# A change to a kernel

A Trainium2 kernel in raw Bass. Each change is traced through the code before it is run; then its result is given, and at the end why.

## The inputs

From the reference program:

~~~python
kernel_name = 'mk_decoder_postln_d1_seqx_r2_33f22c'
~~~

The reference program's inputs, by name, type and shape:

~~~text
x: float32 [8, 100, 512]
ctx_1024: float32 [8, 722, 512]
L0_attn_key: float32 [1024, 4, 512]
L0_attn_value: float32 [1024, 4, 512]
L0_attn_u_w: float32 [1024, 512]
L0_attn_u_b: float32 [1024]
L0_attn_v_w: float32 [1024, 512]
L0_attn_v_b: float32 [1024]
L0_attn_o_w: float32 [512, 1024]
L0_attn_o_b: float32 [512]
L0_attn_pos: float32 [8, 1023]
L0_attn_zero: float32 [8, 1]
L0_attn_neg: float32 [8, 1023]
L0_xattn_Wq: float32 [512, 512]
L0_xattn_bq: float32 [512]
L0_xattn_Wk: float32 [512, 512]
L0_xattn_bk: float32 [512]
L0_xattn_Wv: float32 [512, 512]
L0_xattn_bv: float32 [512]
L0_xattn_Wo: float32 [512, 512]
L0_xattn_bo: float32 [512]
L0_ffn_W1: float32 [8, 2048, 512]
L0_ffn_W2: float32 [8, 512, 2048]
L0_ffn_Wr: float32 [8, 512]
~~~

## The kernel

This version passes the check below. Parts that the changes do not touch are left out, as marked.

~~~python
import numpy as np
import concourse.bass as bass
from concourse import mybir
F32 = mybir.dt.float32
F32R = mybir.dt.float32r
I32 = mybir.dt.int32
ALU = mybir.AluOpType
ACT = mybir.ActivationFunctionType
AX = mybir.AxisListType.X
P = 128
N, L, D = 8, 100, 512
T = N * L
HT = T // 2
KD = D // P
TILES = -(-T // P)
FULL = T // P
LAST = T - FULL * P
F1 = 2 * D
MH = F1 // P
BS = P // N
AH, AD = 16, 32
HB = AH * L // 2
G4 = AH // 4
E, DFF = 8, 2048
CAP = 256
CT = CAP // P
PASSES = -(-T // CAP)
BLOCKS = PASSES * E
RING = 4
EPS = 1e-5
MASKED = -1e30
V0, U0, U1, V1, O0, O1, WK, CTX0, CTX1, WQ, WV, WO = range(12)
FIRST = 12
ORDER = [(1, 0), (1, 1), (2, 0), (1, 2), (2, 1), (1, 3), (2, 2), (2, 3)]
PER = len(ORDER)
W1_PIECE = [ORDER.index((1, q)) for q in range(4)]
W2_PIECE = [ORDER.index((2, q)) for q in range(4)]
EXTRA = 2
def rows(t):
    return min(P, T - t * P)
def decoder_layer(nc, x_tok, x_feat, pieces, ffn_pieces, u_b, v_b, o_b, mix_taps, bq, bk, bv_bo,
                  router_w, out):
    routed = nc.dram_tensor("routed", (BLOCKS * CAP, D), F32, kind="Internal").ap()
    expert_out = nc.dram_tensor("expert_out", (BLOCKS * CAP, D), F32, kind="Internal").ap()
    top = [-(-nc.sbuf_base // 64) * 64]
    def sb(name, shape, dt=F32, offset=None):
        if offset is None:
            offset = top[0]
            top[0] += -(-int(np.prod(shape[1:])) * 4 // 32) * 32
        return nc.alloc_sbuf_tensor_at(name, list(shape), dt, offset=offset)
    FEAT = KD * T * 4
# ... lines 52 to 54 left out
    region_a = top[0]
    xf_hi = sb("xf_hi", [P, KD, T], F32R)
    xf_lo = sb("xf_lo", [P, KD, T], F32R)
    region_b = top[0]
    gated0_hi = sb("gated0_hi", [P, KD, T], F32R)
    gated0_lo = sb("gated0_lo", [P, KD, T], F32R)
    region_c = top[0]
    u_feat = sb("u_feat", [P, KD, T])
    v_tok = sb("v_tok", [P, TILES, 512])
    x = sb("x", [P, TILES, D])
    gated1_hi = sb("gated1_hi", [P, KD, T], F32R, region_a)
    gated1_lo = sb("gated1_lo", [P, KD, T], F32R, region_a + FEAT)
    k_feat = sb("k_feat", [P, KD, T], F32, region_a)
    q_feat = sb("q_feat", [P, KD, T], F32, region_a + FEAT)
    x2_feat = sb("x2_feat", [P, KD, T], F32, region_a)
    squares = sb("squares", [P, KD, T], F32, region_b)
    probs = sb("probs", [L, 2, AH * L], F32, region_b)
    probs_t = sb("probs_t", [L, 2, 2, HB], F32, region_b + 2 * AH * L * 4)
    x_f = sb("x_f", [P, KD, T], F32, region_c)
    x1_hi = sb("x1_hi", [P, KD, T], F32R, region_c)
    x1_lo = sb("x1_lo", [P, KD, T], F32R, region_c + FEAT)
    att_hi = sb("att_hi", [P, KD, T], F32R, region_c)
    att_lo = sb("att_lo", [P, KD, T], F32R, region_c + FEAT)
    moe_top = [region_a]
    def sb_moe(name, shape, dt=F32):
        o = moe_top[0]
        moe_top[0] += int(np.prod(shape[1:])) * 4
        assert moe_top[0] <= region_c
        return sb(name, shape, dt, o)
# ... lines 84 to 96 left out
    v_att = sb("v_att", [L, 2, D], F32, mix_at)
    o_bias = sb("o_bias", [P, D])
    ident = sb("ident", [P, P])
    ones = sb("ones", [P, P])
    before = sb("before", [P, P])
    scale_row = sb("scale_row", [P, T])
    scale_col = sb("scale_col", [P, TILES])
    causal = sb("causal", [L, L])
    zeros = sb("zeros", [P, D])
# ... lines 106 to 128 left out
    def sb_router(name, shape):
        o = router_top[0]
        router_top[0] += -(-int(np.prod(shape[1:])) * 4 // 32) * 32
        assert router_top[0] <= region_c + 2 * FEAT
        return sb(name, shape, F32, o)
# ... lines 134 to 144 left out
    over2 = sb_router("over2", S3)
    gt = sb_router("gt", [P, TILES, E * E])
    eq = sb_router("eq", [P, TILES, E * E])
    r_col = sb_router("r_col", [P, TILES])
    r_col2 = sb_router("r_col2", [P, TILES])
    m_col = sb_router("m_col", [P, 4])
    bank = nc.alloc_psum_tensor("bank", [P, 8, 512], F32)
    def sem(name):
        return nc.alloc_semaphore(name)
    x_in, small_in, bias2_in = sem("x_in"), sem("small_in"), sem("bias2_in")
    xt_in = [sem(f"xt_in{hf}") for hf in range(2)]
    consts = sem("consts")
    w_in = [sem(f"w_in{i}") for i in range(RING)]
    w_hi, w_lo = sem("w_hi"), sem("w_lo")
    sq_done, ssq_mm, rms_done = sem("sq_done"), sem("ssq_mm"), sem("rms_done")
    xf_hi_done, xf_lo_done, mix_done = sem("xf_hi_done"), sem("xf_lo_done"), sem("mix_done")
    u_mm, u_scaled, u_act = sem("u_mm"), sem("u_scaled"), sem("u_act")
    v_mm, v_biased, v_act = sem("v_mm"), sem("v_biased"), sem("v_act")
    y_mm, y_gated, y_hi, y_lo = sem("y_mm"), sem("y_gated"), sem("y_hi"), sem("y_lo")
    res1 = sem("res1")
    o_mm, r1_done, var1, std1, x1_done = sem("o_mm"), sem("r1_done"), sem("var1"), sem("std1"), sem("x1_done")
    x1t_mm, x1t_hi, x1t_lo = sem("x1t_mm"), sem("x1t_hi"), sem("x1t_lo")
    kq_mm, kq_done = sem("kq_mm"), sem("kq_done")
    res2 = sem("res2")
# ... lines 169 to 187 left out
    def released(i):
        if i < FIRST:
            return {U0: (u_mm, 8), V0: (v_mm, TILES), U1: (u_mm, 16), V1: (v_mm, 2 * TILES),
                    O0: (o_mm, TILES), O1: (o_mm, TILES), WK: (kq_mm, 8), CTX0: (va_mm, N // 2),
                    CTX1: (va_mm, N), WQ: (kq_mm, 16), WV: (va_mm, N), WO: (o2_mm, TILES)}[i]
        return expert_piece_released(0, i - FIRST)
    def expert_piece_released(g, j):
        back = 1 if isinstance(j, int) and j < 0 else 0
        which, q = ORDER[j % PER]
        if which == 1:
            return g1_mm, (g - back) * 8 + 2 * q + 2
        return g2_mm, (g - back) * 4 + q + 1
    bc = lambda ap, shape: ap.broadcast_to(list(shape))
    def heads8(a, n, r):
        return a[:, n % 2, r * HB:(r + 1) * HB].rearrange("l (h s) -> l h s", s=L)
    with nc.Block() as block:
        @block.sync
        def _(sp):
            def load_piece(i):
                if i >= RING:
                    sp.wait_ge(w_lo, i - RING + 1)
                src = pieces[i] if i < FIRST else ffn_pieces[i - FIRST]
                sp.dma_start(raw[i % RING][:], src).then_inc(w_in[i % RING], 16)
            def load_x(hf):
                sp.dma_start(x_f[:, :, hf * HT:(hf + 1) * HT], x_feat[:, :, hf * HT:(hf + 1) * HT])\
                  .then_inc(xt_in[hf], 16)
            load_x(0)
            load_piece(V0)
            load_x(1)
            sp.dma_start(v_bias[:], v_b.partition_broadcast(P)).then_inc(small_in, 16)
            sp.dma_start(ub_col[:], u_b).then_inc(small_in, 16)
            sp.dma_start(taps[:], mix_taps).then_inc(small_in, 16)
            sp.dma_start(bq_col[:], bq).then_inc(small_in, 16)
            sp.dma_start(bk_col[:], bk).then_inc(small_in, 16)
            sp.dma_start(wr[:], router_w).then_inc(small_in, 16)
            load_piece(U0)
            load_piece(U1)
            load_piece(V1)
            sp.dma_start(x[:, 0:FULL, :], x_tok[0:FULL * P].rearrange("(t p) d -> p t d", p=P)).then_inc(x_in, 16)
            sp.dma_start(x[0:LAST, FULL, :], x_tok[FULL * P:T]).then_inc(x_in, 16)
            sp.dma_start(o_bias[:], o_b.partition_broadcast(P)).then_inc(x_in, 16)
            load_piece(O0)
            sp.wait_ge(zero_set, 1)
            for g in range(E):
                sp.dma_start(routed[g * CAP:(g + 1) * CAP].rearrange("(n p) d -> p n d", p=P),
                             bc(zeros[:].unsqueeze(1), [P, CT, D])).then_inc(zeroed, 16)
            load_piece(O1)
            load_piece(WK)
            load_piece(CTX0)
            sp.wait_ge(v_biased, 2 * TILES)
            sp.dma_start(att_bias[:], bv_bo.partition_broadcast(P)).then_inc(bias2_in, 16)
            for i in range(CTX1, FIRST + 2):
                load_piece(i)
            def load_expert_pieces(g):
                for j in range(EXTRA, PER + EXTRA):
                    i = FIRST + j
                    sp.wait_ge(w_lo, g * PER + (i - RING + 1))
                    if j == EXTRA:
                        sp.sem_inc(block_begun, 1)
                    src = ffn_pieces[bass.ds((g & (E - 1)) * PER + j, 1)].rearrange("a p n -> (a p) n")
                    sp.dma_start(raw[i % RING][:], src).then_inc(w_in[i % RING], 16)
# ... lines 249 to 264 left out
            for t in range(TILES):
                sp.wait_ge(out_ready, t + 1)
                sp.dma_start(out[t * P:t * P + rows(t)], x[0:rows(t), t, :]).then_inc(out_done, 16)
            sp.wait_ge(out_done, 16 * TILES)
        @block.gpsimd
        def _(pool):
            pool.memset(ident[:], 0.0).then_inc(consts, 1)
            pool.memset(ones[:], 1.0).then_inc(consts, 1)
            pool.memset(before[:], 1.0).then_inc(consts, 1)
            pool.memset(causal[:], 0.0).then_inc(consts, 1)
            pool.memset(lower[:], 1.0).then_inc(consts, 1)
            pool.memset(valid[:], 1.0).then_inc(consts, 1)
            pool.memset(eps_col[:], EPS).then_inc(consts, 1)
            pool.iota(first_row[:], [[CAP, E]], base=0, channel_multiplier=0,
                      allow_small_or_imprecise_dtypes=True).then_inc(consts, 1)
            pool.wait_ge(consts, 8)
            pool.affine_select(out=ident[:], in_=ident[:], compare_op=ALU.not_equal, fill=1.0, base=0,
                               pattern=[[-1, P]], channel_multiplier=1).then_inc(consts, 1)
            pool.affine_select(out=before[:], in_=before[:], compare_op=ALU.is_gt, fill=0.0, base=0,
                               pattern=[[1, P]], channel_multiplier=-1).then_inc(consts, 1)
            pool.affine_select(out=causal[:], in_=causal[:], compare_op=ALU.is_ge, fill=MASKED, base=0,
                               pattern=[[-1, L]], channel_multiplier=1).then_inc(consts, 1)
            pool.affine_select(out=lower[:], in_=lower[:], compare_op=ALU.is_gt, fill=0.0, base=0,
                               pattern=[[1, E], [-1, E]], channel_multiplier=0).then_inc(consts, 1)
            pool.affine_select(out=valid[:, :, 0], in_=valid[:, :, 0], compare_op=ALU.is_ge, fill=0.0,
                               base=T - 1, pattern=[[-P, TILES]], channel_multiplier=-1).then_inc(consts, 1)
            pool.memset(zeros[:], 0.0).then_inc(zero_set, 1)
            for hf in range(2):
                a = x_f[:, :, hf * HT:(hf + 1) * HT]
                pool.wait_ge(xt_in[hf], 16)
                pool.tensor_tensor(squares[:, :, hf * HT:(hf + 1) * HT], a, a, ALU.mult).then_inc(sq_done, 1)
            pool.wait_ge(x_in, 48)
            for r, ts in ((P, slice(0, FULL)), (LAST, slice(FULL, TILES))):
                a = x[0:r, ts, :]
                pool.tensor_tensor(a, a, a, ALU.add).then_inc(res1, 1)
            pool.wait_ge(res1, 2)
            for r, ts in ((P, slice(0, FULL)), (LAST, slice(FULL, TILES))):
                a = x[0:r, ts, :]
                pool.tensor_tensor(a, a, bc(o_bias[0:r].unsqueeze(1), a.shape), ALU.add).then_inc(res1, 1)
            pool.wait_ge(bias2_in, 16)
            pool.wait_ge(x1t_mm, TILES)
            for r, ts in ((P, slice(0, FULL)), (LAST, slice(FULL, TILES))):
                a = x[0:r, ts, :]
                pool.tensor_tensor(a, a, bc(att_bias[0:r, 1:2, :], a.shape), ALU.add).then_inc(res2, 1)
            for n in range(N):
                for r in range(2):
# ... lines 311 to 320 left out
            for t in range(TILES):
                for to in (row1, row2):
                    pool.indirect_dma_start(
                        out=routed, out_offset=bass.IndirectOffsetOnAxis(ap=to[0:rows(t), t:t + 1], axis=0),
                        in_=x[0:rows(t), t, :], in_offset=None).then_inc(scattered, 16)
            pool.wait_ge(scattered, 32 * TILES)
            pool.dma_start(xg[:], routed[0:CAP].rearrange("(s p) d -> p s d", p=P)).then_inc(xg_in, 16)
# ... lines 328 to 334 left out
            def pick(written):
                for t in range(TILES):
                    for c, frm in enumerate((row1, row2)):
                        pool.indirect_dma_start(
                            out=picked[0:rows(t), t, c, :], out_offset=None, in_=written,
                            in_offset=bass.IndirectOffsetOnAxis(ap=frm[0:rows(t), t:t + 1], axis=0))\
                            .then_inc(pick_in[t], 16)
            with pool.If(blocks < E + 1):
# ... lines 343 to 346 left out
        def _(act):
            def split_hi(i):
                act.wait_ge(w_in[i % RING], 16 * (i // RING + 1))
                if i >= RING:
                    act.wait_ge(*released(i - RING))
                act.activation(whi[i % RING][:], raw[i % RING][:], ACT.Copy).then_inc(w_hi, 1)
            def x_hi(hf):
                cols = slice(hf * HT, (hf + 1) * HT)
                act.wait_ge(xt_in[hf], 16)
                act.activation(xf_hi[:, :, cols], x_f[:, :, cols], ACT.Copy).then_inc(xf_hi_done, 1)
            def v_silu(g, t):
                act.wait_ge(v_biased, TILES * g + t + 1)
                act.activation(v_tok[0:rows(t), t, :], v_tok[0:rows(t), t, :], ACT.Silu).then_inc(v_act, 1)
            def u_silu(g, n):
                j, hf = n // 2, n % 2
                a = u_feat[:, j, hf * HT:(hf + 1) * HT]
                act.wait_ge(u_scaled, 8 * g + n + 1)
                act.activation(a, a, ACT.Silu, bias=ub_col[:, 4 * g + j:4 * g + j + 1]).then_inc(u_act, 1)
            def gated_hi(g, j):
                act.wait_ge(y_gated, 4 * g + j + 1)
                act.activation((gated1_hi if g else gated0_hi)[:, j, :], u_feat[:, j, :], ACT.Copy)\
                   .then_inc(y_hi, 1)
            x_hi(0)
            split_hi(V0)
            x_hi(1)
            act.wait_ge(ssq_mm, 1)
            act.activation(scale_col[:, 0:FULL], bank[:, 2, 0:FULL], ACT.Sqrt, scale=1.0 / D)
            act.activation(scale_col[0:LAST, FULL:], bank[0:LAST, 2, FULL:TILES], ACT.Sqrt, scale=1.0 / D)\
               .then_inc(rms_done, 1)
            for hf in range(2):
                act.wait_ge(ssq_mm, hf + 2)
                act.activation(scale_row[:, hf * HT:(hf + 1) * HT], bank[:, hf, 0:HT], ACT.Sqrt, scale=1.0 / D)\
                   .then_inc(rms_done, 1)
            split_hi(U0)
            for t in range(3):
                v_silu(0, t)
            split_hi(U1)
            for t in range(3, TILES):
                v_silu(0, t)
            split_hi(V1)
            act.wait_ge(small_in, 96)
            for n in range(8):
                u_silu(0, n)
            split_hi(O0)
            split_hi(O1)
            gated_hi(0, 0)
            for j in range(4):
                if j < 3:
                    gated_hi(0, j + 1)
                u_silu(1, 2 * j)
                u_silu(1, 2 * j + 1)
            split_hi(WK)
            for t in range(TILES):
                v_silu(1, t)
            split_hi(CTX0)
            for j in range(4):
                gated_hi(1, j)
            act.wait_ge(consts, 13)
            for t in range(TILES):
                r = rows(t)
                act.wait_ge(var1, t + 1)
                act.activation(std[0:r, t % 2:t % 2 + 1], mv[0:r, t % 2, 1:2], ACT.Sqrt,
                               bias=eps_col[0:r, :]).then_inc(std1, 1)
                if t == TILES - 2:
                    split_hi(CTX1)
                    split_hi(WQ)
            def kq(i):
                c, n = divmod(i, 8)
                j, hf = (n % 4, n // 4)
                act.wait_ge(kq_mm, i + 1)
                to, frm = k_feat[:, j, hf * HT:(hf + 1) * HT], bank[:, 6 + i % 2, 0:HT]
                if c:
                    to = q_feat[:, j, :].rearrange("p (n l) -> p n l", n=N)[:, :, hf * L // 2:(hf + 1) * L // 2]
                    frm = frm.rearrange("p (l n) -> p n l", n=N)
                act.activation(to, frm, ACT.Identity, bias=(bq_col if c else bk_col)[:, j:j + 1])\
                   .then_inc(kq_done, 1)
            for i in range(8):
                kq(i)
            for t in range(TILES):
                r = rows(t)
                act.wait_ge(x1t_mm, t + 1)
                act.activation(x1_hi[:, :, t * P:t * P + r],
                               bank[:, 4 + t % 2, :].rearrange("p (k c) -> p k c", k=KD)[:, :, 0:r],
                               ACT.Copy).then_inc(x1t_hi, 1)
            split_hi(WV)
            for i in range(8, 16):
                kq(i)
            def exp_of(n, r):
                act.wait_ge(s_sub, 2 * n + r + 1)
                act.activation(heads8(probs, n, r), heads8(probs, n, r), ACT.Exp, scale=float(AD) ** -0.5)\
                   .then_inc(s_exp, 1)
            def turned(n, r):
                act.wait_ge(pt_mm, 2 * n + r + 1)
                if n >= 2:
                    act.wait_ge(pv_mm, n - 1)
                act.activation(probs_t[:, n % 2, r, :].rearrange("s (j c) -> s j c", j=2),
                               bank[0:L, 4:6, 0:G4 * L], ACT.Copy).then_inc(pt_done, 1)
            def attended_hi(n):
                act.wait_ge(pv_mm, n + 1)
                act.activation(att_hi[:].rearrange("p k (l n) -> p k l n", n=N)[:, :, :, n],
                               bank[:, 7, 0:KD * L].rearrange("p (k c) -> p k c", k=KD), ACT.Copy)\
                   .then_inc(at_hi, 1)
            exp_of(0, 0)
# ... lines 450 to 466 left out
            def x2_out_of_psum(t):
                r = rows(t)
                act.wait_ge(x2t_mm, t + 1)
                act.activation(x2_feat[:, :, t * P:t * P + r],
                               bank[:, 4 + t % 2, :].rearrange("p (k c) -> p k c", k=KD)[:, :, 0:r],
                               ACT.Copy).then_inc(x2t_done, 1)
            for t in range(TILES):
                r = rows(t)
# ... lines 475 to 482 left out
            def expert_hi(g, j):
                i = FIRST + j
                act.wait_ge(w_in[i % RING], (g * 2 + (i // RING + 1)) * 16)
                if j >= RING or not isinstance(g, int):
                    act.wait_ge(*expert_piece_released(g, j - RING))
                else:
                    act.wait_ge(*released(i - RING))
                act.activation(whi[i % RING][:], raw[i % RING][:], ACT.Copy).then_inc(w_hi, 1)
            def expert(g):
                first = isinstance(g, int)
# ... lines 493 to 511 left out
            def results(g):
                act.wait_ge(g2_mm, g * 4)
                act.activation(y_sb[:], bank[:, 4:6, :], ACT.Copy).then_inc(y_read, 1)
                act.wait_ge(y_read, g)
                act.dma_start(expert_out[bass.ds((g - 1) * CAP, CAP)].rearrange("(s p) d -> p s d", p=P),
                              y_sb[:]).then_inc(y_out, 16)
# ... lines 518 to 523 left out
            for t in range(TILES):
                r = rows(t)
                act.wait_ge(var3, t + 1)
                act.activation(std[0:r, t % 2:t % 2 + 1], mv[0:r, t % 2, 1:2], ACT.Sqrt,
                               bias=eps_col[0:r, :]).then_inc(std3, 1)
        @block.vector
        def _(dve):
            steps = [0]
            def link(ins):
                steps[0] += 1
                ins.then_inc(dve_step, 1)
                dve.wait_ge(dve_step, steps[0])
            def f(ap):
                return ap.bitcast(F32)
            def split_lo(i):
                dve.wait_ge(w_hi, i + 1)
                dve.tensor_tensor(wlo[i % RING][:], raw[i % RING][:], f(whi[i % RING][:]), ALU.subtract)\
                   .then_inc(w_lo, 1)
            def x_lo(hf):
                cols = slice(hf * HT, (hf + 1) * HT)
                dve.wait_ge(xf_hi_done, hf + 1)
                dve.tensor_tensor(xf_lo[:, :, cols], x_f[:, :, cols], f(xf_hi[:, :, cols]), ALU.subtract)\
                   .then_inc(xf_lo_done, 1)
            def v_scale(g, t):
                r = rows(t)
                dve.wait_ge(v_mm, TILES * g + t + 1)
                if g and t == 0:
                    dve.wait_ge(y_mm, 4)
                dve.scalar_tensor_tensor(v_tok[0:r, t, :], bank[0:r, 4 + (TILES * g + t) % 2, :],
                                         scale_col[0:r, t:t + 1], v_bias[0:r, g * 512:(g + 1) * 512],
                                         ALU.mult, ALU.add).then_inc(v_biased, 1)
            def u_scale(g, n):
                j, hf = n // 2, n % 2
                cols = slice(hf * HT, (hf + 1) * HT)
                dve.wait_ge(u_mm, 8 * g + n + 1)
                if g:
                    dve.wait_ge(y_lo, j + 1)
                dve.tensor_tensor(u_feat[:, j, cols], bank[:, n % 4, 0:HT], scale_row[:, cols], ALU.mult)\
                   .then_inc(u_scaled, 1)
            def gate(g, j):
                hi, lo = (gated1_hi, gated1_lo) if g else (gated0_hi, gated0_lo)
                a = 6 if j % 2 == 0 else 4
                dve.wait_ge(y_mm, 4 * g + j + 1)
                dve.wait_ge(u_act, 8 * g + 2 * j + 2)
                for b_, c0 in ((a, 0), (a + 1, 512)):
                    u = u_feat[:, j, c0:min(c0 + 512, T)]
                    ins = dve.tensor_tensor(u, bank[:, b_, 0:u.shape[1]], u, ALU.mult)
                ins.then_inc(y_gated, 1)
                dve.wait_ge(y_hi, 4 * g + j + 1)
                dve.tensor_tensor(lo[:, j, :], u_feat[:, j, :], f(hi[:, j, :]), ALU.subtract).then_inc(y_lo, 1)
            x_lo(0)
            split_lo(V0)
            x_lo(1)
            dve.wait_ge(rms_done, 1)
            for r, ts in ((P, slice(0, FULL)), (LAST, slice(FULL, TILES))):
                link(dve.tensor_scalar(scale_col[0:r, ts], scale_col[0:r, ts], 1e-8, None, ALU.add))
                link(dve.reciprocal(scale_col[0:r, ts], scale_col[0:r, ts]))
            dve.wait_ge(small_in, 96)
            v_scale(0, 0)
            v_scale(0, 1)
            split_lo(U0)
            v_scale(0, 2)
            v_scale(0, 3)
            dve.wait_ge(rms_done, 3)
            link(dve.tensor_scalar(scale_row[:], scale_row[:], 1e-8, None, ALU.add))
            link(dve.reciprocal(scale_row[:], scale_row[:]))
            v_scale(0, 4)
            split_lo(U1)
            v_scale(0, 5)
            v_scale(0, 6)
            split_lo(V1)
            dve.wait_ge(consts, 13)
            link(dve.tensor_reduce(same_b[:], ident[:].rearrange("p (b i) -> p b i", i=N), AX, ALU.add))
            dve.tensor_tensor(mix[:].rearrange("p h (b i) -> p h b i", i=N),
                              bc(taps[:].rearrange("p (h i) -> p h i", i=N).unsqueeze(2), [P, MH, BS, N]),
                              bc(same_b[:].unsqueeze(1).unsqueeze(3), [P, MH, BS, N]), ALU.mult)\
                .then_inc(mix_done, 1)
            for n in range(8):
                u_scale(0, n)
            split_lo(O0)
            split_lo(O1)
            gate(0, 0)
            for j in range(4):
                if j < 3:
                    gate(0, j + 1)
                u_scale(1, 2 * j)
                u_scale(1, 2 * j + 1)
            split_lo(WK)
            for t in range(TILES):
                v_scale(1, t)
            split_lo(CTX0)
            for j in range(4):
                gate(1, j)
            def norm_stats(t, var):
                r, b = rows(t), t % 2
                link(dve.bn_stats(bn[0:r, b, :], x[0:r, t, :]))
                dve.bn_aggr(mv[0:r, b, :], bn[0:r, b, :]).then_inc(var, 1)
            def norm_apply(t, std_done, done):
                r, b = rows(t), t % 2
                dve.wait_ge(std_done, t + 1)
                link(dve.reciprocal(rstd[0:r, b:b + 1], std[0:r, b:b + 1]))
                dve.tensor_scalar(x[0:r, t, :], x[0:r, t, :], mv[0:r, b, 0:1], rstd[0:r, b:b + 1],
                                  ALU.subtract, ALU.mult).then_inc(done, 1)
            dve.wait_ge(res1, 4)
            for t in range(TILES):
                r = rows(t)
                dve.wait_ge(o_mm, t + 1)
                dve.tensor_tensor(x[0:r, t, :], bank[0:r, t % 4, :], x[0:r, t, :], ALU.add).then_inc(r1_done, 1)
                dve.wait_ge(r1_done, t + 1)
                norm_stats(t, var1)
# ... lines 634 to 638 left out
            for t in range(TILES):
                r = rows(t)
                dve.wait_ge(x1t_hi, t + 1)
                dve.tensor_tensor(x1_lo[:, :, t * P:t * P + r],
                                  bank[:, 4 + t % 2, :].rearrange("p (k c) -> p k c", k=KD)[:, :, 0:r],
                                  f(x1_hi[:, :, t * P:t * P + r]), ALU.subtract).then_inc(x1t_lo, 1)
            split_lo(WV)
            dve.wait_ge(bias2_in, 16)
            def values_biased(n):
                dve.wait_ge(va_mm, n + 1)
                if n >= 2:
                    dve.wait_ge(pv_mm, n - 1)
                dve.tensor_tensor(v_att[:, n % 2, :], bank[0:L, 6, :], att_bias[0:L, 0, :], ALU.add)\
                   .then_inc(va_done, 1)
            def scores_masked(n, r):
                dve.wait_ge(s_mm, 2 * n + r + 1)
                if n >= 2:
                    dve.wait_ge(pt_mm, 2 * n + r - 3)
                s = probs[:, n % 2, r * HB:(r + 1) * HB].rearrange("l (j g s) -> l j g s", j=2, g=G4)
                dve.tensor_tensor(s, bank[0:L, 2 * r:2 * r + 2, 0:G4 * L].rearrange("l j (g s) -> l j g s", g=G4),
                                  bc(causal[:].unsqueeze(1).unsqueeze(1), [L, 2, G4, L]), ALU.add)\
                   .then_inc(s_read, 1)
            def scores_max(n, r):
                dve.wait_ge(s_read, 2 * n + r + 1)
                dve.tensor_reduce(row_max[:, n % 2, 8 * r:8 * r + 8], heads8(probs, n, r), AX, ALU.max)\
                   .then_inc(s_max, 1)
            def normalised(n, r):
                total = row_sum[:, n % 2, 8 * r:8 * r + 8]
                dve.wait_ge(s_exp, 2 * n + r + 1)
                link(dve.tensor_reduce(total, heads8(probs, n, r), AX, ALU.add))
                link(dve.reciprocal(total, total))
                dve.tensor_tensor(heads8(probs, n, r), heads8(probs, n, r), bc(total.unsqueeze(2), [L, 8, L]),
                                  ALU.mult).then_inc(s_norm, 1)
            def attended_lo(n):
                dve.wait_ge(at_hi, n + 1)
                mine = lambda a: a[:].rearrange("p k (l n) -> p k l n", n=N)[:, :, :, n]
                dve.tensor_tensor(mine(att_lo), bank[:, 7, 0:KD * L].rearrange("p (k c) -> p k c", k=KD),
                                  f(mine(att_hi)), ALU.subtract).then_inc(at_lo, 1)
# ... lines 677 to 706 left out
            for t in range(TILES):
                r = rows(t)
                dve.wait_ge(o2_mm, t + 1)
                ins = dve.tensor_tensor(x[0:r, t, :], bank[0:r, t % 4, :], x[0:r, t, :], ALU.add)
                ins.then_inc(r2_done, 1)
                dve.wait_ge(r2_done, t + 1)
                norm_stats(t, var2)
# ... lines 714 to 753 left out
            with nc.allow_low_precision("whole numbers"):
                dve.tensor_reduce(row1[:], over[:], AX, ALU.add)
                dve.tensor_reduce(row2[:], over2[:], AX, ALU.add).then_inc(rows_ready, 1)
            dve.wait_ge(rows_ready, 1)
            link(dve.tensor_reduce(r_col[:], lg_exp[:], AX, ALU.add))
# ... lines 759 to 763 left out
            link(dve.tensor_reduce(gate2[:], over2[:], AX, ALU.add))
            link(dve.tensor_tensor(r_col[:], gate1[:], gate2[:], ALU.add))
            link(dve.reciprocal(r_col2[:], r_col[:]))
            dve.tensor_tensor(gate1[:], gate1[:], r_col2[:], ALU.mult)
            link(dve.tensor_tensor(gate2[:], gate2[:], r_col2[:], ALU.mult))
            def expert_lo(g, j):
                i = FIRST + j
                dve.wait_ge(w_hi, g * PER + (i + 1))
                dve.tensor_tensor(wlo[i % RING][:], raw[i % RING][:], f(whi[i % RING][:]), ALU.subtract)\
                   .then_inc(w_lo, 1)
# ... lines 774 to 797 left out
            for t in range(TILES):
                r = rows(t)
                dve.wait_ge(pick_in[t], 32)
                for c, gate in enumerate((gate1, gate2)):
                    link(dve.scalar_tensor_tensor(x[0:r, t, :], picked[0:r, t, c, :], gate[0:r, t:t + 1],
                                                  x[0:r, t, :], ALU.mult, ALU.add))
                norm_stats(t, var3)
                if t:
# ... lines 806 to 808 left out
        def _(pe):
            def wh(i, sub=512):
                return (whi[i % RING][:, 0:KD * sub].rearrange("p (k n) -> p k n", k=KD),
                        wlo[i % RING][:, 0:KD * sub].rearrange("p (k n) -> p k n", k=KD))
            def mm3(o, a, b, first, last):
                pe.matmul(o, a[0], b[0], start=first, stop=False)
                pe.matmul(o, a[0], b[1], start=False, stop=False)
                return pe.matmul(o, a[1], b[0], start=False, stop=last)
            xf = (xf_hi, xf_lo)
            def v_tile(g, t):
                idx, r = TILES * g + t, rows(t)
                if idx >= 2:
                    pe.wait_ge(v_biased, idx - 1)
                if g and t == 0:
                    pe.wait_ge(y_gated, 4)
                w = wh(V1 if g else V0)
                for k in range(KD):
                    mm = mm3(bank[0:r, 4 + idx % 2, :], [a[:, k, t * P:t * P + r] for a in xf],
                             [a[:, k, :] for a in w], k == 0, k == KD - 1)
                mm.then_inc(v_mm, 1)
            def u_half(g, n):
                j, hf = n // 2, n % 2
                if 8 * g + n >= 4:
                    pe.wait_ge(u_scaled, 8 * g + n - 3)
                w = wh(U1 if g else U0)
                for k in range(KD):
                    mm = mm3(bank[:, n % 4, 0:HT], [a[:, k, j * P:(j + 1) * P] for a in w],
                             [a[:, k, hf * HT:(hf + 1) * HT] for a in xf], k == 0, k == KD - 1)
                mm.then_inc(u_mm, 1)
            def mix_head(g, j):
                idx = 4 * g + j
                if idx >= 2:
                    pe.wait_ge(y_gated, idx - 1)
                a = 6 if j % 2 == 0 else 4
                for t in range(TILES):
                    r = rows(t)
                    mm = pe.matmul(bank[:, a + t // 4, (t % 4) * P:(t % 4) * P + r],
                                   v_tok[0:r, t, j * P:(j + 1) * P], mix[0:r, 4 * g + j, 0:r],
                                   start=True, stop=True)
                mm.then_inc(y_mm, 1)
            gated = [(gated0_hi, gated0_lo), (gated1_hi, gated1_lo)]
            def project(t, half):
                r = rows(t)
                if half == 0 and t >= 4:
                    pe.wait_ge(r1_done, t - 3)
                w = wh(O1 if half else O0)
                for k in range(KD):
                    mm = mm3(bank[0:r, t % 4, :], [a[:, k, t * P:t * P + r] for a in gated[half]],
                             [a[:, k, :] for a in w], half == 0 and k == 0, half == 1 and k == KD - 1)
                if half:
                    mm.then_inc(o_mm, 1)
            pe.wait_ge(xf_lo_done, 1)
            pe.wait_ge(w_lo, V0 + 1)
            v_tile(0, 0)
            v_tile(0, 1)
            pe.wait_ge(consts, 13)
            pe.wait_ge(sq_done, 2)
            for t in range(TILES):
                r = rows(t)
                for k in range(KD):
                    mm = pe.matmul(bank[0:r, 2, t:t + 1], squares[:, k, t * P:t * P + r], ones[:, 0:1],
                                   start=(k == 0), stop=(k == KD - 1))
            mm.then_inc(ssq_mm, 1)
            for hf in range(2):
                for k in range(KD):
                    mm = pe.matmul(bank[:, hf, 0:HT], ones[:], squares[:, k, hf * HT:(hf + 1) * HT],
                                   start=(k == 0), stop=(k == KD - 1))
                mm.then_inc(ssq_mm, 1)
            pe.wait_ge(xf_lo_done, 2)
            for t in range(2, TILES):
                v_tile(0, t)
            pe.wait_ge(w_lo, U0 + 1)
            pe.wait_ge(rms_done, 3)
            for n in range(8):
                u_half(0, n)
            pe.wait_ge(mix_done, 1)
            pe.wait_ge(v_act, TILES)
            mix_head(0, 0)
            mix_head(0, 1)
            pe.wait_ge(w_lo, U1 + 1)
            for j in range(4):
                u_half(1, 2 * j)
                u_half(1, 2 * j + 1)
                if j < 2:
                    mix_head(0, j + 2)
            pe.wait_ge(w_lo, V1 + 1)
            for t in range(TILES):
                v_tile(1, t)
            pe.wait_ge(y_lo, 4)
            pe.wait_ge(w_lo, O0 + 1)
# ... lines 899 to 915 left out
            def kq(i, w, src):
                n = i % 8
                j = n % 4
                if i >= 2:
                    pe.wait_ge(kq_done, i - 1)
                for k in range(KD):
                    mm = mm3(bank[:, 6 + i % 2, 0:HT], [a[:, k, j * P:(j + 1) * P] for a in w],
                             [a[:, k, :] for a in src], k == 0, k == KD - 1)
                mm.then_inc(kq_mm, 1)
            ctx = [wh(CTX0, HT), wh(CTX1, HT)]
            for hf in range(2):
                pe.wait_ge(w_lo, (CTX1 if hf else CTX0) + 1)
                for j in range(4):
                    kq(4 * hf + j, wh(WK), ctx[hf])
            for t in range(TILES):
                r = rows(t)
                pe.wait_ge(x1_done, t + 1)
                if t >= 2:
                    pe.wait_ge(x1t_lo, t - 1)
                for k in range(KD):
                    mm = pe.transpose(bank[:, 4 + t % 2, k * P:k * P + r], x[0:r, t, k * P:(k + 1) * P],
                                      ident[0:r, 0:r])
                mm.then_inc(x1t_mm, 1)
            pe.wait_ge(x1t_lo, TILES)
# ... lines 940 to 945 left out
            def values(n):
                if n >= 1:
                    pe.wait_ge(va_done, n)
                if n >= 2:
                    pe.wait_ge(pv_mm, n - 1)
                c0 = (n % 4) * L
                for k in range(KD):
                    mm = mm3(bank[0:L, 6, :], [a[:, k, c0:c0 + L] for a in ctx[n // 4]],
                             [a[:, k, :] for a in wh(WV)], k == 0, k == KD - 1)
                mm.then_inc(va_mm, 1)
            def scores(n):
                cols = slice(n * L, (n + 1) * L)
                for r in range(2):
                    if n >= 1:
                        pe.wait_ge(s_read, 2 * n + r - 1)
                    for g in range(G4):
                        for j in range(2 * r, 2 * r + 2):
                            part = slice(AD * j, AD * (j + 1))
                            mm = pe.matmul(bank[0:L, j, g * L:(g + 1) * L], q_feat[part, g, cols],
                                           k_feat[part, g, cols], start=True, stop=True)
                    mm.then_inc(s_mm, 1)
            def probs_turned(n, r):
                pe.wait_ge(s_norm, 2 * n + r + 1)
                if 2 * n + r:
                    pe.wait_ge(pt_done, 2 * n + r)
                for jj in range(2):
                    for g in range(G4):
                        c = ((2 * r + jj) * G4 + g) * L
                        mm = pe.transpose(bank[0:L, 4 + jj, g * L:(g + 1) * L], probs[:, n % 2, c:c + L],
                                          ident[0:L, 0:L])
                mm.then_inc(pt_mm, 1)
# ... lines 977 to 1003 left out
            def x2_transpose(t):
                r = rows(t)
                pe.wait_ge(x2_done, t + 1)
                if t >= 2:
                    pe.wait_ge(x2t_done, t - 1)
                for k in range(KD):
                    mm = pe.transpose(bank[:, 4 + t % 2, k * P:k * P + r], x[0:r, t, k * P:(k + 1) * P],
                                      ident[0:r, 0:r])
                mm.then_inc(x2t_mm, 1)
            def route(t):
                r = rows(t)
                pe.wait_ge(x2t_done, t + 1)
                for k in range(KD):
                    mm = pe.matmul(bank[0:r, 7, t * E:(t + 1) * E], x2_feat[:, k, t * P:t * P + r], wr[:, k, :],
                                   start=(k == 0), stop=(k == KD - 1))
                mm.then_inc(lg_mm, 1)
# ... lines 1020 to 1061 left out
            def through_w2(g, q, back=0):
                i = FIRST + W2_PIECE[q] - PER * back
                pe.wait_ge(w_lo, g * PER + (i + 1))
                pe.wait_ge(h_split, g * 4 + (q + 1 - 4 * back))
                if q == 0 and not isinstance(g, int):
                    pe.wait_ge(y_read, g)
                w = wh(FIRST + W2_PIECE[q])
                for s in range(CT):
                    for ft in range(4):
                        mm = mm3(bank[:, 4 + s, :], [a[:, q % 2, ft, s * P:(s + 1) * P] for a in (h_hi, h_lo)],
                                 [a[:, ft, :] for a in w], q == 0 and ft == 0, q == 3 and ft == 3)
                mm.then_inc(g2_mm, 1)
# ... lines 1074 to 1098 left out
def kernel(x, ctx_1024, L0_attn_key, L0_attn_value, L0_attn_u_w, L0_attn_u_b, L0_attn_v_w, L0_attn_v_b,
# ... lines 1100 to 1104 left out
    def by_k(m):
        return m.reshape(m.shape[0], -1, P).transpose(2, 1, 0)
    def piece(m):
        return by_k(m).reshape(P, -1)
# ... lines 1109 to 1124 left out
    taps = np.tile(np.stack([a[:, N - 1 - j:2 * N - 1 - j] for j in range(N)]).reshape(N, MH * N), (BS, 1))
    def col(b):
        return np.asarray(b).reshape(-1, P).T
# ... lines 1128 to 1136 left out
    args = [nc.dram_tensor(k, v.shape, F32, kind="ExternalInput").ap() for k, v in arrays.items()]
    out = nc.dram_tensor("out", (T, D), F32, kind="ExternalOutput").ap()
# ... lines 1139 to 1142 left out
~~~

## The check

Each version is built for the chip and then run in the instruction-level simulator with its race detector on. The run must end, and the outputs must be finite and agree with the reference within bounds. A version can fail by a data race, a semaphore race, a deadlock, NaN or inf, wrong values, a read of memory that it has not written, or a refusal by the build. The simulator fills memory that was never written with NaN and refuses most reads of bytes that still belong to an earlier tile. The race detector takes semaphore waits and drains, with what follows from them, as order. Queue order serves between TensorE's matmuls and transposes, except in the row-tile case below; on another engine it does not order a compute instruction's write after an earlier compute instruction's read, whatever the distance. It also counts as data races, when nothing orders them, two engines on one PSUM bank and 32-partition quadrant, reads included; two matmuls from different row tiles of one tiling mode into one bank and quadrant; and two Pool instructions in which different Q7 cores both read or both write the same 16 partitions, the cores being counted from each operand's start partition. A wait on an engine's compute instruction covers its earlier compute instructions. Most reads of SBUF or PSUM bytes last written under another tensor's name are refused, padding included.

## Change 1, to the kernel above

~~~diff
--- before.py
+++ after.py
@@ -67,7 +67,8 @@
     k_feat = sb("k_feat", [P, KD, T], F32, region_a)
     q_feat = sb("q_feat", [P, KD, T], F32, region_a + FEAT)
     x2_feat = sb("x2_feat", [P, KD, T], F32, region_a)
-    squares = sb("squares", [P, KD, T], F32, region_b)
+    squares = sb("squares", [P, TILES, D], F32, region_b)
+    diag = sb("diag", [P, T], F32, region_b + TILES * D * 4)
     probs = sb("probs", [L, 2, AH * L], F32, region_b)
     probs_t = sb("probs_t", [L, 2, 2, HB], F32, region_b + 2 * AH * L * 4)
     x_f = sb("x_f", [P, KD, T], F32, region_c)
@@ -151,12 +152,13 @@
     bank = nc.alloc_psum_tensor("bank", [P, 8, 512], F32)
     def sem(name):
         return nc.alloc_semaphore(name)
-    x_in, small_in, bias2_in = sem("x_in"), sem("small_in"), sem("bias2_in")
+    x_in, small_in, o_bias_in, bias2_in = sem("x_in"), sem("small_in"), sem("o_bias_in"), sem("bias2_in")
     xt_in = [sem(f"xt_in{hf}") for hf in range(2)]
     consts = sem("consts")
     w_in = [sem(f"w_in{i}") for i in range(RING)]
     w_hi, w_lo = sem("w_hi"), sem("w_lo")
-    sq_done, ssq_mm, rms_done = sem("sq_done"), sem("ssq_mm"), sem("rms_done")
+    sq_done, rms_done, diag_done = sem("sq_done"), sem("rms_done"), sem("diag_done")
+    scale_mm, scale_row_done = sem("scale_mm"), sem("scale_row_done")
     xf_hi_done, xf_lo_done, mix_done = sem("xf_hi_done"), sem("xf_lo_done"), sem("mix_done")
     u_mm, u_scaled, u_act = sem("u_mm"), sem("u_scaled"), sem("u_act")
     v_mm, v_biased, v_act = sem("v_mm"), sem("v_biased"), sem("v_act")
@@ -214,18 +216,18 @@
             load_x(0)
             load_piece(V0)
             load_x(1)
+            sp.dma_start(x[:, 0:FULL, :], x_tok[0:FULL * P].rearrange("(t p) d -> p t d", p=P)).then_inc(x_in, 16)
+            sp.dma_start(x[0:LAST, FULL, :], x_tok[FULL * P:T]).then_inc(x_in, 16)
+            load_piece(U0)
             sp.dma_start(v_bias[:], v_b.partition_broadcast(P)).then_inc(small_in, 16)
             sp.dma_start(ub_col[:], u_b).then_inc(small_in, 16)
             sp.dma_start(taps[:], mix_taps).then_inc(small_in, 16)
             sp.dma_start(bq_col[:], bq).then_inc(small_in, 16)
             sp.dma_start(bk_col[:], bk).then_inc(small_in, 16)
             sp.dma_start(wr[:], router_w).then_inc(small_in, 16)
-            load_piece(U0)
             load_piece(U1)
             load_piece(V1)
-            sp.dma_start(x[:, 0:FULL, :], x_tok[0:FULL * P].rearrange("(t p) d -> p t d", p=P)).then_inc(x_in, 16)
-            sp.dma_start(x[0:LAST, FULL, :], x_tok[FULL * P:T]).then_inc(x_in, 16)
-            sp.dma_start(o_bias[:], o_b.partition_broadcast(P)).then_inc(x_in, 16)
+            sp.dma_start(o_bias[:], o_b.partition_broadcast(P)).then_inc(o_bias_in, 16)
             load_piece(O0)
             sp.wait_ge(zero_set, 1)
             for g in range(E):
@@ -289,15 +291,12 @@
             pool.affine_select(out=valid[:, :, 0], in_=valid[:, :, 0], compare_op=ALU.is_ge, fill=0.0,
                                base=T - 1, pattern=[[-P, TILES]], channel_multiplier=-1).then_inc(consts, 1)
             pool.memset(zeros[:], 0.0).then_inc(zero_set, 1)
-            for hf in range(2):
-                a = x_f[:, :, hf * HT:(hf + 1) * HT]
-                pool.wait_ge(xt_in[hf], 16)
-                pool.tensor_tensor(squares[:, :, hf * HT:(hf + 1) * HT], a, a, ALU.mult).then_inc(sq_done, 1)
-            pool.wait_ge(x_in, 48)
+            pool.wait_ge(sq_done, TILES)
             for r, ts in ((P, slice(0, FULL)), (LAST, slice(FULL, TILES))):
                 a = x[0:r, ts, :]
                 pool.tensor_tensor(a, a, a, ALU.add).then_inc(res1, 1)
             pool.wait_ge(res1, 2)
+            pool.wait_ge(o_bias_in, 16)
             for r, ts in ((P, slice(0, FULL)), (LAST, slice(FULL, TILES))):
                 a = x[0:r, ts, :]
                 pool.tensor_tensor(a, a, bc(o_bias[0:r].unsqueeze(1), a.shape), ALU.add).then_inc(res1, 1)
@@ -369,20 +368,25 @@
             x_hi(0)
             split_hi(V0)
             x_hi(1)
-            act.wait_ge(ssq_mm, 1)
-            act.activation(scale_col[:, 0:FULL], bank[:, 2, 0:FULL], ACT.Sqrt, scale=1.0 / D)
-            act.activation(scale_col[0:LAST, FULL:], bank[0:LAST, 2, FULL:TILES], ACT.Sqrt, scale=1.0 / D)\
+            act.wait_ge(x_in, 32)
+            for t in range(TILES):
+                r = rows(t)
+                act.activation(squares[0:r, t, :], x[0:r, t, :], ACT.Square, accum_out=scale_col[0:r, t:t + 1])\
+                   .then_inc(sq_done, 1)
+            act.wait_ge(sq_done, TILES)
+            act.activation(scale_col[:, 0:FULL], scale_col[:, 0:FULL], ACT.Sqrt, scale=1.0 / D)
+            act.activation(scale_col[0:LAST, FULL:], scale_col[0:LAST, FULL:], ACT.Sqrt, scale=1.0 / D)\
                .then_inc(rms_done, 1)
-            for hf in range(2):
-                act.wait_ge(ssq_mm, hf + 2)
-                act.activation(scale_row[:, hf * HT:(hf + 1) * HT], bank[:, hf, 0:HT], ACT.Sqrt, scale=1.0 / D)\
-                   .then_inc(rms_done, 1)
             split_hi(U0)
             for t in range(3):
                 v_silu(0, t)
             split_hi(U1)
             for t in range(3, TILES):
                 v_silu(0, t)
+            for hf in range(2):
+                act.wait_ge(scale_mm, hf + 1)
+                act.activation(scale_row[:, hf * HT:(hf + 1) * HT], bank[:, 2 + hf, 0:HT], ACT.Copy)\
+                   .then_inc(scale_row_done, 1)
             split_hi(V1)
             act.wait_ge(small_in, 96)
             for n in range(8):
@@ -549,7 +553,7 @@
                 dve.wait_ge(v_mm, TILES * g + t + 1)
                 if g and t == 0:
                     dve.wait_ge(y_mm, 4)
-                dve.scalar_tensor_tensor(v_tok[0:r, t, :], bank[0:r, 4 + (TILES * g + t) % 2, :],
+                dve.scalar_tensor_tensor(v_tok[0:r, t, :], bank[0:r, 4 + (TILES * g + t) % 4, :],
                                          scale_col[0:r, t:t + 1], v_bias[0:r, g * 512:(g + 1) * 512],
                                          ALU.mult, ALU.add).then_inc(v_biased, 1)
             def u_scale(g, n):
@@ -578,26 +582,28 @@
             for r, ts in ((P, slice(0, FULL)), (LAST, slice(FULL, TILES))):
                 link(dve.tensor_scalar(scale_col[0:r, ts], scale_col[0:r, ts], 1e-8, None, ALU.add))
                 link(dve.reciprocal(scale_col[0:r, ts], scale_col[0:r, ts]))
+            dve.wait_ge(consts, 13)
+            for t in range(TILES):
+                r = rows(t)
+                ins = dve.tensor_scalar(diag[0:r, t * P:t * P + r], ident[0:r, 0:r], scale_col[0:r, t:t + 1], None,
+                                        ALU.mult)
+            ins.then_inc(diag_done, 1)
             dve.wait_ge(small_in, 96)
             v_scale(0, 0)
             v_scale(0, 1)
             split_lo(U0)
-            v_scale(0, 2)
-            v_scale(0, 3)
-            dve.wait_ge(rms_done, 3)
-            link(dve.tensor_scalar(scale_row[:], scale_row[:], 1e-8, None, ALU.add))
-            link(dve.reciprocal(scale_row[:], scale_row[:]))
-            v_scale(0, 4)
+            for t in range(2, 5):
+                v_scale(0, t)
             split_lo(U1)
             v_scale(0, 5)
             v_scale(0, 6)
             split_lo(V1)
-            dve.wait_ge(consts, 13)
             link(dve.tensor_reduce(same_b[:], ident[:].rearrange("p (b i) -> p b i", i=N), AX, ALU.add))
             dve.tensor_tensor(mix[:].rearrange("p h (b i) -> p h b i", i=N),
                               bc(taps[:].rearrange("p (h i) -> p h i", i=N).unsqueeze(2), [P, MH, BS, N]),
                               bc(same_b[:].unsqueeze(1).unsqueeze(3), [P, MH, BS, N]), ALU.mult)\
                 .then_inc(mix_done, 1)
+            dve.wait_ge(scale_row_done, 2)
             for n in range(8):
                 u_scale(0, n)
             split_lo(O0)
@@ -817,13 +823,13 @@
             xf = (xf_hi, xf_lo)
             def v_tile(g, t):
                 idx, r = TILES * g + t, rows(t)
-                if idx >= 2:
-                    pe.wait_ge(v_biased, idx - 1)
+                if idx >= 4:
+                    pe.wait_ge(v_biased, idx - 3)
                 if g and t == 0:
                     pe.wait_ge(y_gated, 4)
                 w = wh(V1 if g else V0)
                 for k in range(KD):
-                    mm = mm3(bank[0:r, 4 + idx % 2, :], [a[:, k, t * P:t * P + r] for a in xf],
+                    mm = mm3(bank[0:r, 4 + idx % 4, :], [a[:, k, t * P:t * P + r] for a in xf],
                              [a[:, k, :] for a in w], k == 0, k == KD - 1)
                 mm.then_inc(v_mm, 1)
             def u_half(g, n):
@@ -858,28 +864,32 @@
                 if half:
                     mm.then_inc(o_mm, 1)
             pe.wait_ge(xf_lo_done, 1)
+            pe.wait_ge(w_hi, V0 + 1)
+            w_hi0, w_lo0 = wh(V0)
+            EARLY = HT // P
+            for t in range(EARLY):
+                for k in range(KD):
+                    for i, a in enumerate(xf):
+                        pe.matmul(bank[:, 4 + t, :], a[:, k, t * P:(t + 1) * P], w_hi0[:, k, :],
+                                  start=(k == 0 and i == 0), stop=False)
             pe.wait_ge(w_lo, V0 + 1)
-            v_tile(0, 0)
-            v_tile(0, 1)
-            pe.wait_ge(consts, 13)
-            pe.wait_ge(sq_done, 2)
-            for t in range(TILES):
-                r = rows(t)
+            for t in range(EARLY):
                 for k in range(KD):
-                    mm = pe.matmul(bank[0:r, 2, t:t + 1], squares[:, k, t * P:t * P + r], ones[:, 0:1],
-                                   start=(k == 0), stop=(k == KD - 1))
-            mm.then_inc(ssq_mm, 1)
+                    mm = pe.matmul(bank[:, 4 + t, :], xf_hi[:, k, t * P:(t + 1) * P], w_lo0[:, k, :],
+                                   start=False, stop=(k == KD - 1))
+                mm.then_inc(v_mm, 1)
+            pe.wait_ge(xf_lo_done, 2)
+            for t in range(EARLY, TILES):
+                v_tile(0, t)
+            pe.wait_ge(diag_done, 1)
             for hf in range(2):
-                for k in range(KD):
-                    mm = pe.matmul(bank[:, hf, 0:HT], ones[:], squares[:, k, hf * HT:(hf + 1) * HT],
-                                   start=(k == 0), stop=(k == KD - 1))
-                mm.then_inc(ssq_mm, 1)
-            pe.wait_ge(xf_lo_done, 2)
-            for t in range(2, TILES):
-                v_tile(0, t)
+                mm = pe.matmul(bank[:, 2 + hf, 0:HT], ones[:], diag[:, hf * HT:(hf + 1) * HT], start=True, stop=True)
+                mm.then_inc(scale_mm, 1)
             pe.wait_ge(w_lo, U0 + 1)
-            pe.wait_ge(rms_done, 3)
-            for n in range(8):
+            u_half(0, 0)
+            u_half(0, 1)
+            pe.wait_ge(scale_row_done, 2)
+            for n in range(2, 8):
                 u_half(0, n)
             pe.wait_ge(mix_done, 1)
             pe.wait_ge(v_act, TILES)
~~~

### Trace

1. The hunks in order.
- `squares` becomes [P, 7, 512] at `region_b`; new `diag` [P, 800] at `region_b + 14336`.
- New semaphores `o_bias_in`, `diag_done`, `scale_mm`, `scale_row_done`; `ssq_mm` is removed.
- SP: the two `x` loads and `load_piece(U0)` move earlier; `o_bias` increments `o_bias_in`.
- Pool: the squaring loop goes; it waits on `sq_done >= 7`, then on `o_bias_in >= 16`.
- ACT: Square with `accum_out` into `scale_col`, Sqrt in place, and copies of banks 2 and 3 into `scale_row`.
- DVE `v_scale`: bank `4 + idx % 4`.
- DVE: seven `tensor_scalar` writes into `diag`; `consts` wait moves up; new wait `scale_row_done >= 2`.
- PE `v_tile`: bank `4 + idx % 4`, wait `v_biased >= idx - 3`.
- PE: three early v tiles in banks 4 to 6, matmul `ones` by `diag` into banks 2 and 3, `u_half` split around `scale_row_done`.

2. Constants and space. T = 800, HT = 400, TILES = 7, FULL = 6, LAST = 32, EARLY = 3, FEAT = 12800. Region b holds 25600 bytes. `squares` takes 7·512·4 = 14336 and `diag` takes 3200, ending at 17536. Both fit, and they overlap nothing live: `gated0_hi` and `gated0_lo` are first written after `y_gated` and `y_hi`, which follow the u and mix matmuls.

3. SP and Pool. `x_in` now has two increments, 32 in total, and ACT waits for `x_in >= 32`, the full count. `o_bias_in` has one DMA and one wait at 16. `small_in` keeps six loads and waits at 96. Does Pool's in-place `x + x` overtake ACT's reads of `x`? `pool.wait_ge(sq_done, TILES)` covers all seven Squares, and through ACT's wait also the arrival of `x`. The removed Pool block takes its `xt_in` waits along; Pool no longer reads `x_f`.

4. ACT on `scale_col`. Square t writes `scale_col[0:r, t]`: 128 partitions for t = 0 to 5, 32 for t = 6. `act.wait_ge(sq_done, TILES)` precedes the Sqrt, whose two reads `[:, 0:6]` and `[0:32, 6:]` match those bytes. `rms_done` reaches 1 on the second Sqrt, which covers the first. Both waits for `rms_done >= 3` are removed in the diff. The value is sqrt(sum of squares / 512), as before. Whether the accumulator starts from zero in each instruction, the Trainium skill does not say; the verdict does not rest on it.

5. Who writes `diag`? The only writer is
`dve.tensor_scalar(diag[0:r, t * P:t * P + r], ident[0:r, 0:r], scale_col[0:r, t:t + 1], None, ALU.mult)`.
- t = 0: partitions 0 to 127, columns 0 to 127.
- t = 3: partitions 0 to 127, columns 384 to 511.
- t = 5: partitions 0 to 127, columns 640 to 767.
- t = 6: r = min(128, 800 − 768) = 32, so partitions 0 to 31, columns 768 to 799.
The last `link` orders the reciprocal before these, and `consts >= 13` orders `ident`. Partitions 32 to 127 of columns 768 to 799 get no write. The diff adds no memset of `diag`.

6. Who reads `diag`? After `pe.wait_ge(diag_done, 1)`:
`pe.matmul(bank[:, 2 + hf, 0:HT], ones[:], diag[:, hf * HT:(hf + 1) * HT], start=True, stop=True)`.
- hf = 0 reads all 128 partitions of columns 0 to 399, written by t = 0 to 3.
- hf = 1 reads all 128 partitions of columns 400 to 799. Columns 400 to 767 are written; columns 768 to 799 only on partitions 0 to 31.
Those columns lie at bytes 14336 + 3072 = 17408 to 17536 of region b. `squares` ends at 14336. `gated0_lo` (from 12800) and `probs_t` (from 12800) cover those bytes but are written only later. So 96 partitions by 32 columns are read without any earlier write under any name. The contraction runs over all 128 partitions with weight 1.0, so a NaN fill would reach `scale_row[:, 768:800]`. This read happens on every schedule that reaches the second matmul.

7. Is that matmul reached without deadlock? PE's early part waits on `xf_lo_done >= 1`, `w_hi >= 1` and `w_lo >= 1`, which need only `x_hi(0)`, `split_hi(V0)`, `x_lo(0)` and `split_lo(V0)`. `v_tile(0, 3)` has no `v_biased` wait. `v_tile(0, 4)` needs `v_biased >= 1`, from `v_scale(0, 0)`, which follows `rms_done >= 1`, the `diag` writes and `small_in`; none of these needs PE beyond `v_mm >= 1`. Tiles 5 and 6 need `v_biased >= 2` and `>= 3`. `v_scale(0, 2)` comes after `split_lo(U0)`, whose `split_hi(U0)` follows the Sqrt and has no release wait. `diag_done` is set by then, so the matmul is reached.

8. The early v tiles and banks. Tile t uses bank 4 + t with `start` only at k = 0, i = 0; each group has its own bank, so no start clears another group. The three products xf_hi·w_hi, xf_lo·w_hi and xf_hi·w_lo match `mm3`. Columns 0 to 383 lie in half 0. `v_mm` counts 1, 2, 3 on each tile's last matmul. Then idx 3 takes bank 7, idx 4 bank 4, idx 5 bank 5, idx 6 bank 6, each after `v_biased >= idx - 3` frees the bank where reused. DVE reads the same bank index. Banks 2 and 3 are unused before the `diag` matmuls. No conflict arises ahead of the read in step 6.

9. Banks 2 and 3 afterwards. ACT copies bank 2 + hf after `scale_mm >= hf + 1`. `u_half(0, 0)` and `(0, 1)` use banks 0 and 1; `u_half(0, 2)` writes bank 2 only after `scale_row_done >= 2`. DVE waits for the same count before reading `scale_row`. ACT reaches the copies after `v_silu(0, 6)`, which needs `v_biased >= 7`, past `split_lo(U1)`; `split_hi(U1)` stands earlier on ACT, so this chain closes.

10. Banks 6 and 7, now shared between v tiles and `mix_head`. `mix_head(0, 0)` follows `v_act >= 7`, hence all seven `v_scale(0, ·)`. For g = 1, idx 7 takes bank 7 after `y_gated >= 4`, which covers the gate reads of banks 4 to 7. Idx 10 takes bank 6 after `v_biased >= 7`; idx 13 takes bank 5 after `v_biased >= 10`. The calls of `mix_head(1, ·)` are in lines 899 to 915, left out.

11. Weighing. The semaphore counts, the bank rotation and the wait chains close in the printed lines. One fault is certain and comes early: the hf = 1 matmul reads `diag[32:128, 768:800]`, which no instruction writes. The check names a read of unwritten memory as a failure of its own, and that read precedes any NaN result. Should the read go through, NaN would enter bank 3, `scale_row`, `u_feat` and the output for the last 32 tokens. The forecast is failure by the read of unwritten memory, with NaN as the second possibility.

Verdict before the run: it reads memory that it has not written, or goes out of bounds (chance of passing: 3 in 100).

### Result

The version read memory that it had not written, or went out of bounds.

~~~text
RuntimeError: Attempt to read data for sbuf tensor diag_74 (id: 31) accessed memory that's partially uninitialized
~~~

## Trying a fix

Steps 5 and 6 already found this fault: the message's partly uninitialized `diag_74` is `diag`, whose partitions 32 to 127 in columns 768 to 799 stay unwritten. The repair must put zeros there before the hf = 1 matmul, ordered before the last `tensor_scalar`.

~~~diff
--- before.py
+++ after.py
@@ -584,4 +584,5 @@
                 link(dve.reciprocal(scale_col[0:r, ts], scale_col[0:r, ts]))
             dve.wait_ge(consts, 13)
+            link(dve.memset(diag[:, FULL * P:T], 0.0))
             for t in range(TILES):
                 r = rows(t)
~~~

The memset zeroes all 128 partitions of columns 768 to 799, `link` orders it before the overlapping write, and `diag_done` covers both for PE. The zeros add nothing to the column sums. The helper counts the extra `dve_step` itself, and no space is added. The remaining risk is a hidden second fault: the shared banks 4 to 7 around `mix_head(1, j)`, whose calls are left out, or the accumulator values. The printed chains close, so passing is likely. Chance of passing: 83 in 100.

The patched version passed the check.

The run confirms that zeros in the last 32 columns, ordered by `link`, close the read; it does not test the memset without that wait, and the patched version was not run on a chip. The patch cures the fault and keeps every part of the change. It gives up only one more DVE instruction and wait ahead of the `diag` writes. The forecast's risk around `mix_head(1, j)` rests on left-out lines. Zeros are not the only repair, although the text before the run says that the repair must put them there: by the code the `hf = 1` matmul could also be split so that columns 768 to 799 contract over partitions 0 to 31 alone (not run).

## Why change 1 failed

The rule that decides the case comes from the check: every byte of a `pe.matmul` operand must be written before it is read, whatever the product then does with it.

Before the change the matmuls with `ones` read `squares`, which Pool wrote on all 128 partitions, half by half, ahead of `pe.wait_ge(sq_done, 2)`. No short last tile cut the partitions of that operand.

By the code a chip would be harmed too (not run): stale SBUF values would be added with weight 1.0 into `scale_row` for tokens 768 to 799.

The trace in hindsight. Steps 5 and 6 decided it by setting the partitions written against the partitions read; the byte range 17408 to 17536 recounts correctly.

The result settles that the read is refused, so the NaN path of step 11 was not run. It also bears out step 7: the matmul is reached without deadlock. Step 10 left the `mix_head(1, ·)` calls open as left-out lines; the patched version keeps the same bank rotation and meets no conflict in the check. The doubt in step 4 about the accumulator's start stays open for the chip; in the simulator the outputs of the patched version agree with the reference. The trace named no second fault, and none showed.

To carry over. When a change builds a matmul operand tile by tile with `0:r` partition slices and the last tile is short, compare the partitions written with the partitions the matmul contracts over. The remainder must be written before the read, here with zeros, or be left out of the contraction.
